# A change to a kernel

A Trainium2 kernel in raw Bass. Each change is traced through the code before it is run; then its result is given, and at the end why.

## The inputs

From the reference program:

~~~python
kernel_name = 'mk_perceiver_d1_seqx_r2_40a6de'
~~~

The reference program's inputs, by name, type and shape:

~~~text
x: float32 [4, 128, 512]
ctx_1024: float32 [4, 2048, 512]
L0_xattn_Wq: float32 [512, 512]
L0_xattn_bq: float32 [512]
L0_xattn_Wk: float32 [512, 512]
L0_xattn_bk: float32 [512]
L0_xattn_Wv: float32 [512, 512]
L0_xattn_bv: float32 [512]
L0_xattn_Wo: float32 [512, 512]
L0_xattn_bo: float32 [512]
L0_attn_Wq: float32 [512, 512]
L0_attn_Wk: float32 [512, 512]
L0_attn_Wv: float32 [512, 512]
L0_attn_Eq: float32 [129, 32]
L0_attn_Ek: float32 [129, 32]
L0_attn_Ev: float32 [129, 32]
L0_ffn_Wq: float32 [512, 512]
L0_ffn_bq: float32 [512]
L0_ffn_Wk: float32 [512, 512]
L0_ffn_bk: float32 [512]
L0_ffn_Wv: float32 [512, 512]
L0_ffn_bv: float32 [512]
L0_ffn_Wp: float32 [512, 512]
L0_ffn_bp: float32 [512]
L0_ffn_Wr: float32 [15, 512]
L0_ffn_br: float32 [15]
L0_ffn_Ws: float32 [2, 512]
L0_ffn_bs: float32 [2]
L0_ffn_temperature: float32 [16, 1, 1]
L0_ffn_query_embedding: float32 [16, 1, 32]
~~~

## The kernel

This version passes the check below. Parts that the changes do not touch are left out, as marked.

~~~python
from contextlib import ExitStack
import concourse.bass as bass
import numpy as np
from concourse import mybir
F32 = mybir.dt.float32
F32R = mybir.dt.float32r
ACT = mybir.ActivationFunctionType
ALU = mybir.AluOpType
AX = mybir.AxisListType
P = 128
B = 4
D = 512
C = D // P
H = 16
HD = D // H
J = P // HD
# ... lines 17 to 22 left out
LB = 16
LG = P // LB
WIN = P + LB - 1
ROWS = J * WIN
RUN = ROWS - LB + 1
PITCH = ROWS + LB + 4
GROUP = B * LB * PITCH - LB
SIDE = B * LB
# ... lines 31 to 33 left out
SCALE = float(HD) ** -0.5
def program(nc, a, out):
    with ExitStack() as ctx:
# ... lines 37 to 47 left out
        blocks = sb("blocks", [P, G, J, P])
# ... lines 49 to 66 left out
        ev_rel = extra[:, :].rearrange("p (l d) -> p l d", d=HD)
# ... lines 68 to 71 left out
        tab = sb("tab", [P, 3, 2 * P])
# ... lines 73 to 82 left out
        w_gate = sb("w_gate", [P, C, HD])
# ... lines 84 to 88 left out
        ps = ctx.enter_context(nc.psum_tensor("ps", [P, 8, 512], F32))
# ... lines 90 to 133 left out
        def ln_bank(k, b):
            return (b, LN_BANKS[b], (4, 5, 6, 0)[b])[k]
        def ln_source(k, b):
            return (x_res[:, b, :], ps[:, OUT_BANKS[b], :], ps[:, b, :])[k]
        wq_raw, wk_raw, wv_raw = (half(0, 16 * n, 16 * n + 16) for n in range(3))
        pos_w = tab[:, 2, :]
        k_lb = v_buf[:, 0].rearrange("p b n -> p (b n)").rearrange("p (h l b) -> p h l b", h=C, b=B)
        q_lb = k_t[:, :, :].rearrange("p h (l b) -> p h l b", b=B)
        def q_rows(hg):
            spare, at = (extra, B * ROWS) if hg < 2 else (flat, 6 * B * ROWS)
            return spare[:, at + hg % 2 * D:at + hg % 2 * D + D]
        def k_rows(hg):
            return v_buf[:, 1, hg, :]
        def by_row(t):
            return t.rearrange("p l b -> p b l")
        scratch = nc.dram_tensor("rel_scratch", (2, C, LG * GROUP), F32, kind="Internal").ap()
        ring = blocks[:, :].rearrange("p g j q -> p (g j q)")
        flat = s_buf[:, :, :, :].rearrange("p n h q -> p (n h q)")
        def staged(n):
            base = (n + 2) % SLOTS * SLOT
            return ring[:, base:base + 2 * ROWS].rearrange("p (g j w) -> p g j w", g=2, j=J)
        def slot_landed(engine, *slots):
            for slot in slots:
                n = (slot - 2) % SLOTS
                engine.wait_ge(s[f"rel_out_{n}"], 32 * len(range(n, NROUND, SLOTS)))
        def rows_of(t):
# ... lines 160 to 162 left out
        def rq_part(u):
            slot = u % 3
            if slot == 2:
                return rows_of(extra[:, 0:B * ROWS])
            return rows_of(flat[:, (C + slot) * B * ROWS:(C + slot + 1) * B * ROWS])
        def heads(t):
            return t.rearrange("p b (j w) -> p b j w", j=J)[:, :, :, 0:P]
        lg_all = flat[:, 0:G * ROWS].rearrange("p (u b j w) -> p u b j w", u=C, b=B, j=J)[:, :, :, :, 0:P]
        def lg(u):
            return flat[:, u * B * ROWS:(u + 1) * B * ROWS].rearrange("p (n w) -> p n w", w=WIN)[:, :, 0:P]
        ev_rows = v_buf[:, 1]
        def per_head(t, b):
            return t[:, :].rearrange("p (c b j o) -> p b c j o", c=C, b=B, o=1)[:, b].broadcast_to([P, C, J, HD])
        def by_head(t):
            return t.rearrange("p (c j d) -> p c j d", c=C, j=J)
# ... lines 178 to 186 left out
        names = """x_in_0 x_in_1 x_in_2 x_in_3 wq_in wk_in wv_in cols_in bv_in bo_in tab_in ctx_in_0 ctx_in_1 ctx_hi ctx_lo wq_split xq_split wkv_hi wkv_lo wraw_in wodd_in wsplit_hi wsplit_lo wo_lo wq2_lo
# ... lines 188 to 192 left out
            zero_done wkb_ev_in kf_evac kr_evac qr_evac q2_psum q2_evac k2_psum v2_psum v2_evac rel_psum rq_evac rk_evac
# ... lines 194 to 204 left out
        WEIGHTS = [("Wo1", "kv_psum", k_step(T - 1, C - 1) + 1), ("Wk2", "kv_psum", 8 * T), ("Wq2", "wo_psum", B), ("Wv2", "k2_psum", C),
                   ("Wq3", "q2_psum", C), ("Wk3", "v2_psum", B), ("Wv3", "q3_psum", B), ("Wp3", "k3_psum", C)]
        @block.sync
        def _(sp):
            def load(dst, src, name):
                sp.dma_start(dst, src).then_inc(s[name], 16)
            first, rest = slice(0, C // 2), slice(C // 2, C)
# ... lines 212 to 219 left out
            load(tab[:, :, 0:2 * P - 1], a["RelTab"], "tab_in")
# ... lines 221 to 223 left out
            def ctx_load(t):
                if t >= 2:
                    sp.wait_ge(s["ctx_hi"], C * (t - 1))
                    sp.wait_ge(s["ctx_lo"], C * (t - 1))
# ... lines 228 to 235 left out
            def weight_load(n):
                if n < 2:
                    sp.wait_ge(s["ctx_hi"], C * (T - 1 + n))
                    sp.wait_ge(s["ctx_lo"], C * (T - 1 + n))
                elif n == 3:
                    sp.wait_ge(s["av_done"], C * T)
                    sp.wait_ge(s["wsplit_hi"], 2)
                else:
                    sp.wait_ge(s["wo_lo" if n == 2 else "wsplit_lo"], C if n == 2 else n - 1)
                if n == 4:
                    sp.wait_ge(s["wq2_lo"], 1)
# ... lines 247 to 253 stand in the diff
                    src = staged(n)[side * SIDE:(side + 1) * SIDE]
                    load(dst, src.rearrange("p g j w -> p g (j w)"), f"rel_out_{n % SLOTS}")
            def rel_load(kind, u):
                for n in (4 * u + 2 * kind, 4 * u + 2 * kind + 1):
                    sp.wait_ge(s[f"rel_out_{n % SLOTS}"], 32 * (n // SLOTS + 1))
                first = (u + kind * C) * LG * GROUP + LB - 1
                rows = bass.AP(scratch.tensor, first, [[B * PITCH - 1, P], [PITCH, B], [1, RUN]])
                if kind and u == C - 1:
                    sp.wait_ge(s["wsplit_lo"], 3)
                dst = rk_part(u) if kind else rq_part(u)
                load(dst[:, :, 0:RUN], rows, f"rk_in_{u}" if kind else f"rq_in_{u}")
# ... lines 265 to 268 left out
            for u in range(C):
                if u == 3:
                    sp.wait_ge(s["lg_psum"], 1)
# ... lines 272 to 280 left out
            sp.wait_ge(s["lg_psum"], 3)
            load(ev_rel, a["EvRel"], "wkb_ev_in")
            weight_load(5)
            sp.wait_ge(s["ev2"], 4)
            load(bias3, a["bias3"].rearrange("(o n) e -> o n e", o=1).broadcast_to([P, 3, D]), "ctxb_b3_in")
            weight_load(6)
            weight_load(7)
            for b in range(B):
                sp.wait_ge(s["fin_done"], b + 1)
                sp.dma_start(out[b], x_res[:, b, :]).then_inc(s["out_done"], 16)
            sp.wait_ge(s["out_done"], 16 * B)
        @block.tensor
        def _(pe):
            mm = nc.tensor.matmul
# ... lines 295 to 297 left out
                pe.wait_ge(s["ln_done"], B * k + b + 1)
                for c in range(C):
                    last = nc.tensor.transpose(ps[:, ln_bank(k, b), c * P:(c + 1) * P], y[:, b, c * P:(c + 1) * P], ident[:])
                last.then_inc(s["tr_done"], 1)
            def proj_t(slot, bank, done, hg, low_ready=None, x_parts=x_parts):
                for n, (u, v) in enumerate(PARTS):
                    if n == 2 and low_ready is not None:
                        pe.wait_ge(s[low_ready[0]], low_ready[1])
                    for c in range(C):
# ... lines 307 to 318 stand in the diff
                    if n == 2 and low_ready is not None:
                        pe.wait_ge(s[low_ready[0]], low_ready[1])
                    for c in range(C):
                        last = mm(ps[:, bank, :], x_parts[u][:, c, b * P:(b + 1) * P], w_parts[v][:, slot, c, :],
                                  start=n + c == 0, stop=n == 2 and c == C - 1)
                last.then_inc(done, 1)
            def residual_in(b):
                if b == 0:
                    pe.wait_ge(s["xb_done"], 1)
                    pe.wait_ge(s["kv_evac"], 8 * T)
                elif b == 1:
                    pe.wait_ge(s["attn_dve"], T + 2)
                mm(ps[:, OUT_BANKS[b], :], ident[:], x_res[:, b, :], start=True, stop=False, skip_group_check=True)
            def out_term(b, c, u, v, last):
                return mm(ps[:, OUT_BANKS[b], :], ctx_parts[1][u][:, c, b * P:(b + 1) * P], w_parts[v][:, 0, c, :],
                          start=False, stop=last, skip_group_check=True)
# ... lines 335 to 351 left out
            def out_proj(slot, bank, done, b, x_parts=x_parts, low_ready=None):
                for n, (u, v) in enumerate(PARTS):
                    if n == 2 and low_ready is not None:
                        pe.wait_ge(s[low_ready], b + 1)
                    for c in range(C):
                        last = mm(ps[:, bank, :], x_parts[u][:, b, c * P:(c + 1) * P], w_parts[v][:, slot, c, :],
                                  start=n + c == 0, stop=n == 2 and c == C - 1)
                last.then_inc(done, 1)
            def weight_ready(n):
                pe.wait_ge(s["wsplit_lo"], n)
            def project_k(t, i, products=slice(0, 3 * C)):
# ... lines 363 to 371 left out
                for n in range(3 * C)[products]:
# ... lines 373 to 375 left out
                    last = mm(ps[:, k_bank(t, i), :], w_parts[v][:, 0, n % C, i * P:(i + 1) * P],
                              ctx_parts[t % 2][u][:, n % C, :], start=n == 0, stop=n == 3 * C - 1, skip_group_check=True)
                if products.stop == 3 * C:
                    last.then_inc(s["kv_psum"], 1)
            def project_v(t, b, products=slice(0, 3 * C)):
# ... lines 381 to 386 left out
                elif (t, b) == (T - 1, 3):
                    pe.wait_ge(s["kv_evac"], v_step(t, 1) + 1)
                elif v_bank(t, b) == 4:
                    pe.wait_ge(s["kv_evac"], v_step(t, b))
                elif v_bank(t, b) == 6:
# ... lines 392 to 394 left out
                for n in range(3 * C)[products]:
                    u, v = PARTS[n // C]
                    last = mm(ps[:, v_bank(t, b), :], ctx_parts[t % 2][u][:, n % C, b * P:(b + 1) * P],
                              w_parts[v][:, 1, n % C, :], start=n == 0, stop=n == 3 * C - 1, skip_group_check=True)
                if products.stop == 3 * C:
                    last.then_inc(s["kv_psum"], 1)
            def score(t, w):
# ... lines 402 to 411 left out
                for b in range(B):
                    for j in range(J):
                        rows, keys = slice(j * HD, (j + 1) * HD), slice(b * P, (b + 1) * P)
                        pair = ps[:, j, :].rearrange("p (i q v) -> p i q v", i=2, v=2)[:, b // 2, :, b % 2]
                        last = mm(pair, k_t[rows, w, keys], q_t[rows, w, keys], start=True, stop=True, skip_group_check=True)
                last.then_inc(s["s_psum"], 1)
            def attend(t, w):
# ... lines 419 to 424 left out
                elif w < 3:
# ... lines 426 to 431 left out
                bank = av_bank(t, w)
                probs = piece(t, 2 * w, 2).rearrange("p e (u i q v) -> p (e u) i q v", u=2, i=2, v=2)
                for b in range(B):
                    for j in range(J):
                        h = w * J + j
                        last = mm(ps[j * HD:(j + 1) * HD, bank, b * P:(b + 1) * P], v_of(t)[:, b, h * HD:(h + 1) * HD],
                                  probs[:, j, b // 2, :, b % 2], start=b == 0 and (opens or t == 0),
                                  stop=opens or t == T - 1, skip_group_check=True)
# ... lines 440 to 442 left out
            def head_sums(n):
                for p in range(n):
                    pe.wait_ge(s["exp_done"], 8 * (T - 1) + p + 1)
                    for u in range(2):
                        last = mm(ps[:, 1, :], ident[:], piece(T - 1, p)[:, 0, u * D:(u + 1) * D], start=p + u == 0,
                                  stop=p == n - 1 and u == 1, skip_group_check=True)
                last.then_inc(s["s_psum"], 1)
            def keep_warm(bank, n):
                for _ in range(n):
                    mm(ps[:, bank, 0:P], ident[:], ident[:], start=True, stop=True, skip_group_check=True)
            def first_keys(k, n):
# ... lines 454 to 457 left out
                elif v:
# ... lines 459 to 461 left out
                for hg in range(C):
                    for c in (2 * k, 2 * k + 1):
                        last = mm(ps[:, k_bank(0, hg), :], w_parts[v][:, 0, c, hg * P:(hg + 1) * P], x_parts[u][:, c, :],
                                  start=(k, n, c) == (0, 0, 0), stop=(k, n, c) == (1, 2, C - 1), skip_group_check=True)
                    if (k, n) == (1, 2):
                        last.then_inc(s["kv_psum"], 1)
            def query(hg, n):
# ... lines 469 to 477 left out
                elif v:
# ... lines 479 to 481 left out
                for c in range(C):
                    last = mm(ps[:, q_bank(hg), :], (wq_hi, wq_lo)[v][:, c, hg * P:(hg + 1) * P], (xq_hi, xq_lo)[u][:, c, :],
                              start=n == 0 and c == 0, stop=n == 1 and c == C - 1, skip_group_check=True)
# ... lines 485 to 502 left out
            mm(ps[:, 0, 0:2 * P - 1], r_all[0:HD, :], pos_w[0:HD, 0:2 * P - 1], start=True,
               stop=True).then_inc(s["pos_psum"], 1)
            query(0, 1)
            def gather(w):
# ... lines 507 to 509 left out
                mm(ps[:, av_bank(T - 2, w), :], ident[:], acc[:, w // 2, :], start=True, stop=False, skip_group_check=True)
# ... lines 511 to 515 left out
            project_v(0, 0, slice(0, AHEAD))
            score(0, C - 1)
            project_v(0, 0, slice(AHEAD, 3 * C))
# ... lines 519 to 522 left out
            for t in range(2, T):
                last_tile = t == T - 1
                project_k(t, 0, slice(0 if t == 2 else AHEAD, 3 * C))
# ... lines 526 to 531 left out
                project_k(t, 2, slice(0, AHEAD))
                score(t, 1)
                project_k(t, 2, slice(AHEAD, 3 * C))
# ... lines 535 to 543 left out
                else:
                    project_k(t + 1, 0, slice(0, AHEAD))
# ... lines 546 to 575 left out
            def first_keys2():
                weight_ready(1)
                pe.wait_ge(s["x1_done"], 1)
                for part in range(2):
                    pe.wait_ge(s["x_hi_done"], 2 * C + 2 * part + 2)
                    cols_b = slice(2 * part * P, 2 * part * P + 2 * P)
                    for v in range(2):
                        for c in range(C):
                            mm(ps[:, 4, cols_b], w_parts[v][:, 1, c, 0:P], x_hi[:, c, cols_b],
                               start=part + v + c == 0, stop=False, skip_group_check=True)
                pe.wait_ge(s["x_lo_done"], 2 * C)
                for c in range(C):
# ... lines 588 to 633 stand in the diff
            def logits(u):
                pe.wait_ge(s[f"rq_in_{u}"], 16)
                if u == 0:
                    pe.wait_ge(s["kr_evac"], C)
                else:
                    pe.wait_ge(s["lg_done"], u)
                for j in (0, 2, 3, 1):
                    if u == 0 and j == 1:
                        pe.wait_ge(s["qr_evac"], C)
                    for b in range(B):
                        mm(ps[:, 4 + j, b * P:(b + 1) * P], heads(rq_part(u))[:, b, j, :], ident[:],
                           start=b == 0, stop=False, is_transpose=True, skip_group_check=True)
                for b in range(B):
                    for j in range(J):
                        rows = slice(j * HD, (j + 1) * HD)
                        last = mm(ps[:, 4 + j, b * P:(b + 1) * P], q_rows(u)[rows, b * P:(b + 1) * P],
                                  k_rows(u)[rows, b * P:(b + 1) * P], start=False, stop=True, skip_group_check=True)
                last.then_inc(s["lg_psum"], 1)
            def attention_t(u, batches=range(B)):
# ... lines 653 to 657 left out
                elif u == 2:
                    pe.wait_ge(s["v2_evac"], 3)
                elif u == C - 1:
                    pe.wait_ge(s["lg_done"], C + 1)
                for b in batches:
                    if u in (1, 2):
                        pe.wait_ge(s["at_done"], B * (u - 1) + b + 1)
                        if (u, b) == (1, 1):
                            pe.wait_ge(s["v2_evac"], 2)
                    if u == C - 1:
                        pe.wait_ge(s["exp2"], C + b)
                    for j in range(J):
# ... lines 670 to 682 stand in the diff
            logits(0)
            for n in range(14, 16):
                relative(n)
            logits(1)
            values2(0, 0)
            attention_t(0)
            logits(2)
            values2(1, 1)
            attention_t(1)
# ... lines 692 to 695 left out
            def attend2(hg):
                for b in range(B):
                    if hg == C - 1:
                        pe.wait_ge(s["at_done"], 3 * B + b + 1)
                    for j in range(J):
                        part = slice((hg * J + j) * HD, (hg * J + j + 1) * HD)
                        last = mm(ps[j * HD:(j + 1) * HD, b, hg * P:(hg + 1) * P], v_buf[:, 1, b, part],
                                  probs_t(hg)[:, b, j, :], start=hg == 0, stop=hg == C - 1, skip_group_check=True)
# ... lines 704 to 713 left out
            def attended_t(b):
                pe.wait_ge(s["av2_evac"], b + 1)
                for hg in range(C):
                    last = mm(ps[:, b, hg * P:(hg + 1) * P], k_t[:, b, hg * P:(hg + 1) * P], ident[:],
                              start=hg == 0, stop=False, is_transpose=True, skip_group_check=True)
                last.then_inc(s["av2_t"], 1)
            pe.wait_ge(s["wkb_ev_in"], 32)
            for bank in range(4):
                if bank == 1:
                    for b in range(B):
                        attended_t(b)
                for n in range(8):
                    for i in range(4):
                        l = i * HD + bank * 8 + n
                        last = mm(ps[i * HD:(i + 1) * HD, 4 + bank, n * 64:(n + 1) * 64], ev_rel[:, l, :],
                                  blocks[:, :, :, l].rearrange("p (u b) j -> p b u j", u=C), start=n == 0, stop=n == 7,
                                  skip_group_check=True)
                last.then_inc(s["ev2"], 1)
            def queries3(b):
                if b == 0:
                    weight_ready(4)
                for n, (u, v) in enumerate(PARTS):
# ... lines 736 to 743 left out
                    for c in range(C):
                        last = mm(ps[:, THIRD_BANKS[b], :], x_parts[u][:, c, b * P:(b + 1) * P], w_parts[v][:, 0, c, :],
                                  start=n + c == 0, stop=n == 2 and c == C - 1, skip_group_check=True)
                last.then_inc(s["q3_psum"], 1)
            def table_values(b):
                pe.wait_ge(s["av2_done"], b + 1)
                pe.wait_ge(s["ev_mul"], b + 1)
                mm(ps[:, b, :], ident[:], ev_rows[:, b, :], start=False, stop=True,
                   skip_group_check=True).then_inc(s["x2_psum"], 1)
            def add_zeros(n):
                for _ in range(n):
                    mm(ps[:, B - 1, 0:P], m_all[:], ident[:], start=False, stop=False, skip_group_check=True)
# ... lines 756 to 784 left out
            def logits3(u):
# ... lines 786 to 791 left out
                for b in range(B):
                    for j in range(J):
                        rows = slice(j * HD, (j + 1) * HD)
                        cols_b = slice(b * P, (b + 1) * P)
                        last = mm(ps[:, j, cols_b], q3_t[rows, u, cols_b], k_t[rows, u, cols_b], start=True, stop=True,
                                  skip_group_check=True)
                last.then_inc(s["lg3_psum"], 1)
            def attention3_t(u, batches=range(B)):
                pe.wait_ge(s["exp3"], u + 1)
                for b in batches:
# ... lines 802 to 805 left out
                    for j in range(J):
                        last = nc.tensor.transpose(ps[:, THIRD_BANKS[b], j * P:(j + 1) * P], lg3(u)[:, b * J + j, :], ident[:])
                    last.then_inc(s["at3_psum"], 1)
            def values3_sum(u):
# ... lines 810 to 813 left out
                for b in range(B):
                    for j in range(J):
                        h = u * J + j
                        last = mm(ps[j * HD:(j + 1) * HD, b, u * P:(u + 1) * P], v_buf[:, 1, b, h * HD:(h + 1) * HD],
                                  probs_t(u)[:, b, j, :], start=u == 0, stop=u == C - 1, skip_group_check=True)
                    if u == C - 1:
                        last.then_inc(s["av3"], 1)
            def gates():
                pe.wait_ge(s["ot3_done"], B)
                for hg in range(C):
                    for b in range(B):
                        last = mm(ps[b * HD:(b + 1) * HD, THIRD_BANKS[0], 0:P], w_gate[:, hg, :],
                                  k_t[:, b, hg * P:(hg + 1) * P], start=hg == 0, stop=hg == C - 1, skip_group_check=True)
# ... lines 827 to 871 left out
        def _(act):
            copy = nc.scalar.copy
# ... lines 874 to 876 left out
            def weight_hi(n):
                if n == 1:
                    act.wait_ge(s["wodd_in"], 16)
                elif n == 3:
# ... lines 881 to 884 left out
                copy(w_hi[:, n % 2], weight_raw(n)).then_inc(s["wsplit_hi"], 1)
            def ctx_split(t, b):
# ... lines 887 to 890 left out
                rows = slice(b * P, (b + 1) * P)
                copy(ctx_parts[t % 2][0][:, :, rows], raw_of(t)[:, :, rows]).then_inc(s["ctx_hi"], 1)
# ... lines 893 to 898 left out
            def v_copy(t, b):
# ... lines 900 to 902 left out
                elif t >= 2:
                    act.wait_ge(s["av_done"], C * (t - 1))
                copy(v_of(t)[:, b, :], ps[:, v_bank(t, b), :]).then_inc(s["kv_evac"], 1)
            def s_copy(t, w):
# ... lines 907 to 909 left out
                for u in range(2):
                    copy(piece(t, 2 * w + u).rearrange("p e (u n) -> p (e u) n", u=2),
                         ps[:, 2 * u:2 * u + 2, :]).then_inc(s["s_evac"], 1)
            def late_copy(t, w):
# ... lines 914 to 916 left out
                copy((late if t > 0 else acc)[:, w // 2, :], ps[:, av_bank(t, w), :]).then_inc(s["late_evac"], 1)
# ... lines 918 to 926 left out
            def first_weight_hi(k, name):
                part = slice(2 * k, 2 * k + 2)
                act.wait_ge(s[name], 16)
                copy(w_hi[:, 0, part], wk_raw[:, part]).then_inc(s["wkv_hi"], 1)
            def first_ctx_hi(k, name):
                act.wait_ge(s[name], 16)
                for c in (2 * k, 2 * k + 1):
                    copy(x_hi[:, c, :], raw[:, c, :]).then_inc(s["ctx_hi"], 1)
            def query_hi(b):
                act.wait_ge(s["tr_done"], b + 1)
                copy(xq_hi[:, :, b * P:(b + 1) * P],
# ... lines 938 to 953 left out
            copy(wq_hi[:, 0:2], wq_raw[:, 0:2]).then_inc(s["wq_split"], 1)
# ... lines 955 to 1022 left out
            def split_hi(k, b):
# ... lines 1024 to 1026 left out
                copy(x_hi[:, :, b * P:(b + 1) * P],
# ... lines 1028 to 1033 left out
            for c in range(C):
                act.wait_ge(s["av_done"], C * (T - 1) + c + 1)
                copy(odd_hi[:, c, :], ps[:, av_bank(T - 1, c), :]).then_inc(s["x_hi_done"], 1)
            def residual1(b):
                act.wait_ge(s["ln_done"], B + b + 1)
                copy(x_res[:, b, :], ps[:, OUT_BANKS[b], :]).then_inc(s["x1_done"], 1)
            for b in range(B - 1):
                ln_std(1, b)
                residual1(b)
            ln_std(1, B - 1)
            for b in range(B):
                split_hi(1, b)
# ... lines 1046 to 1060 stand in the diff
            def exp2(u):
                if u < C - 1:
                    act.wait_ge(s["sub2"], u + 1)
                    nc.scalar.activation(lg(u), lg(u), ACT.Exp, scale=SCALE).then_inc(s["exp2"], 1)
                    return
                for b in range(B):
                    if b % 2 == 0:
                        act.wait_ge(s["sub2"], C + b // 2)
                    for n in range(b * J, b * J + J):
                        last = nc.scalar.activation(lg(u)[:, n, :], lg(u)[:, n, :], ACT.Exp, scale=SCALE,
                                                    bias=rmax[:, u * H + n:u * H + n + 1])
                    last.then_inc(s["exp2"], 1)
            def at_copy(u):
                base = 0 if u < C - 1 else 4
                slot_landed(act, *((0, 1), (2, 3), (4,), (5,))[u])
                for b in range(B):
                    act.wait_ge(s["at_psum"], B * u + b + 1)
                    copy(probs_t(u)[:, b], ps[:, base + b, :].rearrange("p (j l) -> p j l", j=J)).then_inc(s["at_done"], 1)
            keys2(0)
# ... lines 1080 to 1087 stand in the diff
            relative(15)
            exp2(0)
            values2(0, 0)
            at_copy(0)
            exp2(1)
            values2(1, 1)
            at_copy(1)
            values2(2, 0)
            exp2(2)
            at_copy(2)
# ... lines 1098 to 1100 left out
            for b in range(B):
                act.wait_ge(s["av2"], b + 1)
                copy(k_t[:, b, :], ps[:, b, :]).then_inc(s["av2_evac"], 1)
            weight_hi(5)
            def residual2(b):
                act.wait_ge(s["ln_done"], 2 * B + b + 1)
                copy(x_res[:, b, :], ps[:, b, :]).then_inc(s["x2_done"], 1)
# ... lines 1108 to 1133 left out
            def at3_copy(u):
                for b in range(B):
                    act.wait_ge(s["at3_psum"], B * u + b + 1)
                    copy(probs_t(u)[:, b], ps[:, THIRD_BANKS[b], :].rearrange("p (j q) -> p j q", j=J)).then_inc(s["at3_done"], 1)
# ... lines 1138 to 1158 left out
            for b in range(B):
                act.wait_ge(s["av3"], b + 1)
                copy(k_t[:, b, :], ps[:, b, :]).then_inc(s["ot3_evac"], 1)
            for b in range(B):
                act.wait_ge(s["ot3_done"], b + 1)
                copy(x_hi[:, b, :], k_t[:, b, :]).then_inc(s["ot3_hi"], 1)
# ... lines 1165 to 1167 left out
        def _(pool):
# ... lines 1169 to 1181 left out
            def v_bias(t, b):
                pool.wait_ge(s["kv_evac"], v_step(t, b) + 1)
                v = v_of(t)[:, b, :]
                pool.tensor_tensor(v, v, bv_all, ALU.add).then_inc(s["v_ready"], 1)
            def ctx_split(t, b):
                pool.wait_ge(s["ctx_hi"], B * t + b + 1)
                rows = slice(b * P, (b + 1) * P)
                hi, lo = ctx_parts[t % 2]
                pool.tensor_tensor(lo[:, :, rows], raw_of(t)[:, :, rows], hi[:, :, rows],
# ... lines 1191 to 1194 left out
            def out_weight_lo(c):
                pool.wait_ge(s["wsplit_hi"], 1)
                done = pool.tensor_tensor(w_lo[:, 0, c], raw[:, c], w_hi[:, 0, c], ALU.subtract)
                done.then_inc(s["wo_lo"], 1)
            def spread(t, n):
                return t[:, :].rearrange("p (o q u) -> p o q u", o=1, u=1).broadcast_to([P, n, P, 2])
            def pairs(t, p, n):
                return piece(t, p, n).rearrange("p e (u q v) -> p (e u) q v", q=P, v=2)
            def subtract(t):
                pool.wait_ge(s["m_done"], 2 * t + 1)
                part = pairs(t, 6, 2)
                pool.tensor_tensor(part, part, spread(m_all, 8), ALU.subtract).then_inc(s["sub_pool"], 1)
            def normalise(t, first=8 - POOL_PIECES, end=8):
                pool.wait_ge(s["r_done"], 2 * t + 1)
                for p in range(first, end):
                    part = pairs(t, p, 1)
                    pool.tensor_tensor(part, part, spread(r_all, 4), ALU.mult).then_inc(s["attn_pool"], 1)
            def late_add(t, w):
# ... lines 1213 to 1216 left out
                pool.tensor_tensor(acc[:, n, :], acc[:, n, :], late[:, n, :], ALU.add).then_inc(s["acc_done"], 1)
# ... lines 1218 to 1221 left out
            bo = bo_all.rearrange("p (o e) -> p o e", o=1).broadcast_to([P, B, D])
            pool.tensor_tensor(x_res[:], x_res[:], bo, ALU.add).then_inc(s["xb_done"], 1)
            for t in range(T):
                if 1 <= t < T - 1:
                    normalise(t - 1)
                elif t == T - 1:
# ... lines 1228 to 1267 left out
            bp = bias3[:, 2:3, :].broadcast_to([P, B, D])
            pool.tensor_tensor(x_res[:], x_res[:], bp, ALU.add).then_inc(s["xp_done"], 1)
# ... lines 1270 to 1273 left out
        def _(dve):
# ... lines 1275 to 1286 left out
            def split_lo(k, b):
                dve.wait_ge(s["x_hi_done"], B * (k + 1) + b + 1)
                cols_b = slice(b * P, (b + 1) * P)
# ... lines 1290 to 1295 left out
            def first_weight_lo(k):
                part = slice(2 * k, 2 * k + 2)
                dve.wait_ge(s["wkv_hi"], k + 1)
                tt(w_lo[:, 0, part], wk_raw[:, part], w_hi[:, 0, part], ALU.subtract).then_inc(s["wkv_lo"], 1)
# ... lines 1300 to 1315 left out
            for b in range(B):
                dve.wait_ge(s["x_hi_done"], b + 1)
                cols_b = slice(b * P, (b + 1) * P)
# ... lines 1319 to 1322 left out
            tt(pos_w[0:HD, 0:2 * P - 1], tab[0:HD, 1, 0:2 * P - 1], tab[0:HD, 2, 0:2 * P - 1],
# ... lines 1324 to 1329 left out
            nc.vector.tensor_copy(pos_w[0:SIDE, 0:2 * P - 1], ps[0:SIDE, 0, 0:2 * P - 1]).then_inc(s["pos_done"], 1)
            nc.vector.tensor_copy(pos_w[SIDE:P, LB:2 * P - 1], ps[SIDE:P, 0, 0:2 * P - 1 - LB]).then_inc(s["pos_done"], 1)
# ... lines 1332 to 1340 left out
            def pairs(t, p, n):
# ... lines 1342 to 1362 left out
            def subtract(t):
                dve.wait_ge(s["m_done"], 2 * t + 2)
                for u in range(3):
                    part = pairs(t, 2 * u, 2)
                    tt(part, part, m_wide.broadcast_to([P, 8, P, 2]), ALU.subtract).then_inc(s["sub_dve"], 1)
            def total(t, k):
# ... lines 1369 to 1372 left out
                nc.vector.tensor_reduce(r_ps if k == 0 else z_next[:, k % 2, :], over_pairs(t, p, n), AX.XY,
                                        ALU.add).then_inc(s["sum_done"], 1)
            def inverse(t):
                dve.wait_ge(s["sum_done"], 3 * t + 2)
                tt(r_ps, r_ps, z_next[:, 1, :], ALU.add).then_inc(s["z_steps"], 1)
# ... lines 1378 to 1380 left out
                tt(r_ps, r_ps, z_next[:, 0, :], ALU.add).then_inc(s["z_steps"], 1)
# ... lines 1382 to 1387 left out
            def inverse_last():
                t = T - 1
                dve.wait_ge(s["sum_done"], 3 * t + 2)
                tt(r_ps, r_ps, z_next[:, 1, :], ALU.add).then_inc(s["z_steps"], 1)
                total(t, 2)
                dve.wait_ge(s["s_psum"], C * T + 1)
                nc.vector.tensor_reduce(m_next[:, 0, :], ps[:, 1, :].rearrange("p (u q v) -> p q u v", u=2, v=2), AX.XY,
                                        ALU.add).then_inc(s["sum_done"], 1)
                dve.wait_ge(s["sum_done"], 3 * t + 3)
                dve.wait_ge(s["z_steps"], 2 * t + 1)
                tt(r_ps, r_ps, z_next[:, 0, :], ALU.add).then_inc(s["z_steps"], 1)
                dve.wait_ge(s["sum_done"], 3 * t + 4)
                dve.wait_ge(s["z_steps"], 2 * t + 2)
                tt(r_ps, r_ps, m_next[:, 0, :], ALU.add).then_inc(s["z_steps"], 1)
# ... lines 1402 to 1406 left out
            def normalise(t):
                dve.wait_ge(s["r_done"], 2 * t + 2)
                for p, n in ((0, 2),) if t < T - 1 else ((0, 2), (2, 2), (4, 2)):
                    part = pairs(t, p, n)
                    tt(part, part, r_wide.broadcast_to([P, 4 * n, P, 2]), ALU.mult).then_inc(s["attn_dve"], 1)
# ... lines 1412 to 1442 left out
            for b in range(B):
                moments1(b)
                normalised(1, b)
            for b in range(B):
                split_lo(1, b)
            dve.wait_ge(s["wsplit_hi"], 3)
            tt(w_lo[:, 0, 2:4], raw[:, 2:4], w_hi[:, 0, 2:4], ALU.subtract).then_inc(s["wq2_lo"], 1)
            dve.wait_ge(s["soft_act"], 2)
            nc.vector.scalar_tensor_tensor(soft[:, 0], temp[:], 0.0, soft[:, 2], ALU.max, ALU.add).then_inc(s["soft_dve"], 1)
# ... lines 1452 to 1465 stand in the diff
                dve.wait_ge(s["lg_psum"], u + 1)
                dve.wait_ge(s[f"rk_in_{u}"], 16)
                part = heads(rk_part(u))
                tt(part, ps[:, 4:8, :].rearrange("p j (b m) -> p b j m", b=B), part, ALU.add).then_inc(s["lg_done"], 1)
            def softmax2(u):
                dve.wait_ge(s["lg_done"], u + 1)
                nc.vector.tensor_reduce(rmax[:, u * H:(u + 1) * H], lg(u), AX.X, ALU.max).then_inc(s["max2"], 1)
                dve.wait_ge(s["max2"], u + 1)
                tt(lg(u), lg(u), keys(rmax, u), ALU.subtract).then_inc(s["sub2"], 1)
            def softmax2_last(n):
                u = C - 1
                part = heads(rk_part(u))[:, 2 * n:2 * n + 2]
                tt(part, ps[:, 4:8, :].rearrange("p j (b m) -> p b j m", b=B)[:, 2 * n:2 * n + 2], part,
                   ALU.add).then_inc(s["lg_done"], 1)
                dve.wait_ge(s["lg_done"], C + n)
                top = rmax[:, u * H + 8 * n:u * H + 8 * n + 8]
                nc.vector.tensor_reduce(top, lg(u)[:, 8 * n:8 * n + 8], AX.X, ALU.max).then_inc(s["max2"], 1)
                dve.wait_ge(s["max2"], C + n)
                nc.vector.tensor_scalar(top, top, -SCALE, None, ALU.mult).then_inc(s["sub2"], 1)
            def total2(u):
# ... lines 1486 to 1499 stand in the diff
                if hg < C - 1:
                    query_rows(hg)
            for u in range(C - 1):
                add2(u)
                softmax2(u)
            total2(0)
            dve.wait_ge(s["lg_psum"], C)
            dve.wait_ge(s["rk_in_3"], 16)
            softmax2_last(0)
            softmax2_last(1)
            dve.wait_ge(s["v2_psum"], B)
            nc.vector.tensor_copy(v_buf[:, 1, B - 1, :], ps[:, 1, :]).then_inc(s["v2_dve"], 1)
            for u in range(1, C):
                total2(u)
            dve.wait_ge(s["sum2"], C)
            nc.vector.reciprocal(rinv[:], rsum[:]).then_inc(s["rinv2"], 1)
            dve.wait_ge(s["rinv2"], 1)
            dve.wait_ge(s["x1_done"], B)
            for b in range(B):
# ... lines 1519 to 1521 left out
                tt(ps[:, b, :], ps[:, b, :], x_res[:, b, :], ALU.add).then_inc(s["av2_done"], 1)
            def ev_transpose(b):
                if b == 0:
                    dve.wait_ge(s["ev2"], 4)
                cols_ev = ps[:, 4:8, :].rearrange("p a n -> p (a n)").rearrange("p (l n) -> p n l", l=HD)
                nc.vector.transpose(ev_rows[:, b, :].rearrange("p (n d) -> p n d", d=HD),
# ... lines 1528 to 1544 left out
            def bias_q3(b):
                dve.wait_ge(s["q3_psum"], b + 1)
                tt(q3[:, b, :], ps[:, THIRD_BANKS[b], :], bias3[:, 0, :], ALU.add).then_inc(s["q3_bias"], 1)
            def squares3(b):
                dve.wait_ge(s["q3_sq"], b + 1)
                nc.vector.tensor_reduce(rsum[:, b * H:(b + 1) * H], sq3[:, b, :].rearrange("p (h d) -> p h d", d=HD), AX.X,
                                        ALU.add).then_inc(s["q3_ss"], 1)
            def bias_v3(b):
                dve.wait_ge(s["v3_psum"], b + 1)
                tt(v_buf[:, 1, b, :], ps[:, THIRD_BANKS[b], :], bias3[:, 1, :], ALU.add).then_inc(s["v3_done"], 1)
            def softmax3(u):
                dve.wait_ge(s["lg3_psum"], u + 1)
                part = ps[:, 0:J, :].rearrange("p j (b m) -> p b j m", b=B)
                top = rmax[:, u * H:(u + 1) * H]
                nc.vector.tensor_reduce(top.rearrange("p (b j) -> p b j", b=B), part, AX.X, ALU.max).then_inc(s["max3"], 1)
                dve.wait_ge(s["max3"], u + 1)
                wide = top.rearrange("p (b j o) -> p b j o", b=B, o=1).broadcast_to([P, B, J, P])
                tt(lg3(u).rearrange("p (b j) m -> p b j m", b=B), part, wide, ALU.subtract).then_inc(s["sub3"], 1)
            def total3(u):
                dve.wait_ge(s["exp3"], u + 1)
                nc.vector.tensor_reduce(rsum[:, u * H:(u + 1) * H], lg3(u), AX.X, ALU.add).then_inc(s["sum3"], 1)
# ... lines 1566 to 1584 left out
            tt(r3.rearrange("p (b h) -> p b h", b=B), rinv[:, :].rearrange("p (b h) -> p b h", b=B),
               soft[:, 0:1, 0:H].broadcast_to([P, B, H]), ALU.mult).then_inc(s["q3_rsp"], 1)
            dve.wait_ge(s["q3_rsp"], 2)
            for b in range(B):
                dst = q3[:, b, :].rearrange("p (h d) -> p h d", d=HD)
                tt(dst, dst, r3[:, b * H:(b + 1) * H].rearrange("p (h o) -> p h o", o=1).broadcast_to([P, H, HD]),
                   ALU.mult).then_inc(s["q3_done"], 1)
            dve.wait_ge(s["qe_done"], 1)
            for hg in (2, 3):
                dve.wait_ge(s["q3t_psum"], hg + 1)
                nc.vector.tensor_scalar(q3_t[:, hg, :], ps[:, hg, :], cols[:, 3, hg:hg + 1], None,
                                        ALU.add).then_inc(s["q3t_dve"], 1)
# ... lines 1597 to 1623 left out
            tt(gate[:], ps[:, THIRD_BANKS[1], 0:P].rearrange("p (b g) -> p b g", b=B)[:, :, 0:NG],
               b_gate[:, :].rearrange("p (o g) -> p o g", o=1).broadcast_to([P, B, NG]), ALU.add).then_inc(s["g_bias"], 1)
# ... lines 1626 to 1630 left out
            tt(routed, routed, gtmp[:, :, 0:1].broadcast_to([P, B, NR]), ALU.subtract).then_inc(s["g_sub"], 1)
            tt(shared, shared, gtmp[:, :, 1:2].broadcast_to([P, B, 2]), ALU.subtract).then_inc(s["g_sub"], 1)
# ... lines 1633 to 1635 left out
            nc.vector.tensor_reduce(gtmp[:, :, 2], routed, AX.X, ALU.add).then_inc(s["g_steps"], 1)
            nc.vector.tensor_reduce(gtmp[:, :, 3], shared, AX.X, ALU.add).then_inc(s["g_steps"], 1)
            dve.wait_ge(s["g_top"], B)
            nc.vector.tensor_reduce(gtmp[:, :, 4], top8[:, :, 0:3], AX.X, ALU.add).then_inc(s["g_steps"], 1)
# ... lines 1640 to 1642 left out
            tt(shared, shared, gtmp[:, :, 3:4].broadcast_to([P, B, 2]), ALU.mult).then_inc(s["g_steps"], 1)
# ... lines 1644 to 1646 left out
            tt(gtmp[:, :, 5], gate[:, :, NR], gate[:, :, NR + 1], ALU.add).then_inc(s["g_steps"], 1)
# ... lines 1648 to 1653 left out
            tt(rstd[:], gtmp[:, :, 6], gtmp[:, :, 7], ALU.add).then_inc(s["g_steps"], 1)
            dve.wait_ge(s["g_steps"], 10)
            dve.wait_ge(s["xp_done"], 1)
            for b in range(B):
                dve.wait_ge(s["y_psum"], b + 1)
                nc.vector.scalar_tensor_tensor(x_res[:, b, :], ps[:, b, :], rstd[:, b:b + 1], x_res[:, b, :],
                                               ALU.mult, ALU.add).then_inc(s["fin_done"], 1)
def kernel(**inputs):
# ... lines 1662 to 1668 left out
    arrays = {
# ... lines 1670 to 1677 left out
        "RelTab": np.tile(np.stack([f["L0_attn_Ek"][np.clip(127 - span, -64, 64) + 64].T,
                                    f["L0_attn_Eq"][np.clip(span - 127, -64, 64) + 64].T,
                                    f["L0_attn_Ek"][np.clip(span - 127, -64, 64) + 64].T], axis=1), (J, 1, 1)),
        "Wq3": chunks(f["L0_ffn_Wq"].T), "Wk3": chunks(f["L0_ffn_Wk"].T), "Wv3": chunks(f["L0_ffn_Wv"].T),
        "Wp3": chunks(f["L0_ffn_Wp"].T),
        "Wg": chunks(np.concatenate([f["L0_ffn_Wr"], f["L0_ffn_Ws"], np.zeros((HD - NG, D), np.float32)]).T),
        "bg": np.concatenate([f["L0_ffn_br"], f["L0_ffn_bs"]]),
        "temp": f["L0_ffn_temperature"].reshape(H),
        "temp_rows": np.repeat(f["L0_ffn_temperature"].reshape(C, J), HD, axis=1).T,
# ... lines 1687 to 1690 left out
    aps = {k: nc.dram_tensor("in_" + k, v.shape, mybir.dt.from_np(v.dtype), kind="ExternalInput").ap()
           for k, v in arrays.items()}
    out = nc.dram_tensor("out", (B, P, D), F32, kind="ExternalOutput").ap()
# ... lines 1694 to 1696 left out
~~~

## The check

Each version is built for the chip and then run in the instruction-level simulator with its race detector on. The run must end, and the outputs must be finite and agree with the reference within bounds. A version can fail by a data race, a semaphore race, a deadlock, NaN or inf, wrong values, a read of memory that it has not written, or a refusal by the build. The simulator fills memory that was never written with NaN and refuses most reads of bytes that still belong to an earlier tile.

## Change 1, to the kernel above

~~~diff
--- before.py
+++ after.py
@@ -247,7 +247,7 @@
                 load(weight_raw(n), a[WEIGHTS[n][0]], "wodd_in" if n in (1, 3) else "wraw_in")
             def rel_store(n):
                 kind = n // 2 % 2
-                sp.wait_ge(s["rk_evac" if kind else "rq_evac"], n // 4 * 2 + n % 2 + 1)
+                sp.wait_ge(s["rk_evac" if kind else "rq_evac"], 2 * (n // 4 * 2 + n % 2 + 1))
                 first = (n // 4 + kind * C) * LG * GROUP + 4 * (n % 2) * GROUP
                 for side in range(2):
                     dst = bass.AP(scratch.tensor, first + side * GROUP, [[PITCH, SIDE], [2 * GROUP, 2], [1, ROWS]])
@@ -307,12 +307,12 @@
                         last = mm(ps[:, bank, :], w_parts[v][:, slot, c, hg * P:(hg + 1) * P], x_parts[u][:, c, :],
                                   start=n + c == 0, stop=n == 2 and c == C - 1)
                 last.then_inc(done, 1)
-            def proj_half(slot, bank, done, hg, k):
+            def proj_part(slot, bank, done, hg, k, of):
                 terms = [(u, v, c) for u, v in PARTS for c in range(C)]
-                for u, v, c in terms[6 * k:6 * k + 6]:
+                for u, v, c in terms[len(terms) * k // of:len(terms) * (k + 1) // of]:
                     last = mm(ps[:, bank, :], w_parts[v][:, slot, c, hg * P:(hg + 1) * P], x_parts[u][:, c, :],
                               start=(u, v, c) == terms[0], stop=(u, v, c) == terms[-1], skip_group_check=True)
-                if k == 1:
+                if k == of - 1:
                     last.then_inc(done, 1)
             def proj_n(slot, bank, done, b, x_parts=x_parts, low_ready=None):
                 for n, (u, v) in enumerate(PARTS):
@@ -588,46 +588,46 @@
                     last = mm(ps[:, 4, :], w_hi[:, 1, c, 0:P], x_lo[:, c, :], start=False, stop=c == C - 1,
                               skip_group_check=True)
                 last.then_inc(s["k2_psum"], 1)
-            def keys2(hg, k):
+            def keys2(hg, k, of=2):
                 if k == 0:
-                    pe.wait_ge(s["kf_evac"], hg)
+                    pe.wait_ge(s["kf_evac"], 2 * hg)
                     pe.wait_ge(s["kr_evac"], hg)
-                proj_half(1, 4, s["k2_psum"], hg, k)
-            def queries2(hg, k):
+                proj_part(1, 4, s["k2_psum"], hg, k, of)
+            def queries2(hg, k, of=2):
                 if k == 0 and hg > 0:
-                    pe.wait_ge(s["q2_evac"], hg)
+                    pe.wait_ge(s["q2_evac"], 2 * hg)
                     pe.wait_ge(s["qr_evac"], hg)
                 if k == 0 and hg == 0:
                     weight_ready(2)
                     pe.wait_ge(s["wq2_lo"], 1)
                     pe.wait_ge(s["x1_done"], 2)
-                proj_half(0, 5, s["q2_psum"], hg, k)
-            def relative(n):
+                proj_part(0, 5, s["q2_psum"], hg, k, of)
+            def relative_half(n, g):
                 hg, kind, part = n // 4, n // 2 % 2, n % 2
                 rows_lb, table = (q_lb, 0) if kind else (k_lb, 1)
                 if n == 0:
                     pe.wait_ge(s["x1_done"], B)
-                elif n % 4 in (1, 2):
-                    pe.wait_ge(s["rq_evac"], 2 * hg + n % 4)
                 else:
-                    pe.wait_ge(s["rk_evac"], 2 * ((n - 1) // 4) + (1 if n % 4 == 3 else 2))
-                if part == 0:
-                    pe.wait_ge(s["q2_evac" if kind else "kf_evac"], hg + 1)
+                    before = (n - 1) // 4 * 2 + (n - 1) % 2
+                    pe.wait_ge(s["rk_evac" if (n - 1) // 2 % 2 else "rq_evac"], 2 * before + g + 1)
+                pe.wait_ge(s["q2_evac" if kind else "kf_evac"], 2 * hg + part + 1)
+                for side in range(2):
+                    for j in range(J):
+                        r = 4 * part + 2 * g + side
+                        rows = slice(j * HD, (j + 1) * HD)
+                        group = rows_lb[rows, hg, r * LB:(r + 1) * LB, :].rearrange("p l b -> p (l b)")
+                        window = P - LB * (r + 1)
+                        last = mm(ps[side * SIDE:(side + 1) * SIDE, j, g * WIN:(g + 1) * WIN], group,
+                                  tab[rows, table, window:window + WIN], start=True, stop=True, skip_group_check=True)
+                last.then_inc(s["rel_psum"], 1)
+            def relative(n):
                 for g in range(2):
-                    for side in range(2):
-                        for j in range(J):
-                            r = 4 * part + 2 * g + side
-                            rows = slice(j * HD, (j + 1) * HD)
-                            group = rows_lb[rows, hg, r * LB:(r + 1) * LB, :].rearrange("p l b -> p (l b)")
-                            window = P - LB * (r + 1)
-                            last = mm(ps[side * SIDE:(side + 1) * SIDE, j, g * WIN:(g + 1) * WIN], group,
-                                      tab[rows, table, window:window + WIN], start=True, stop=True, skip_group_check=True)
-                last.then_inc(s["rel_psum"], 1)
+                    relative_half(n, g)
             def values2(b, bank):
                 if b == 0:
                     weight_ready(3)
                 if b == 0:
-                    pe.wait_ge(s["rk_evac"], 2 * C)
+                    pe.wait_ge(s["rk_evac"], 4 * C)
                 else:
                     pe.wait_ge(s["at_done"], (2, B + 1, 2 * B + 2)[b - 1])
                 proj_n(1, bank, s["v2_psum"], b)
@@ -670,13 +670,23 @@
                         last = nc.tensor.transpose(ps[:, base + b, j * P:(j + 1) * P], lg_all[:, u, b, j, :], ident[:])
                     last.then_inc(s["at_psum"], 1)
             first_keys2()
-            for k in range(2):
-                queries2(0, k)
-                relative(k)
+            queries2(0, 0, 4)
+            relative(0)
+            for g in range(2):
+                queries2(0, 1 + g, 4)
+                relative_half(1, g)
+            queries2(0, 3, 4)
             for hg in range(1, C):
-                for k in range(2):
-                    keys2(hg, k)
-                    relative(4 * hg - 2 + k)
+                if hg == 1:
+                    for k in range(2):
+                        keys2(1, k, 4)
+                        relative(2 + k)
+                    for k in range(2, 4):
+                        keys2(1, k, 4)
+                else:
+                    for k in range(2):
+                        keys2(hg, k)
+                        relative(4 * hg - 2 + k)
                 for k in range(2):
                     queries2(hg, k)
                     relative(4 * hg + k)
@@ -1046,15 +1056,20 @@
             residual1(B - 1)
             def keys2(hg):
                 act.wait_ge(s["k2_psum"], hg + 1)
-                copy(by_row(k_lb[:, hg]), ps[:, 4, :].rearrange("p (b l) -> p b l", b=B)).then_inc(s["kf_evac"], 1)
+                for rows in (slice(0, SIDE), slice(SIDE, P)):
+                    copy(by_row(k_lb[:, hg, rows]),
+                         ps[:, 4, :].rearrange("p (b l) -> p b l", b=B)[:, :, rows]).then_inc(s["kf_evac"], 1)
             def queries2(hg):
                 act.wait_ge(s["q2_psum"], hg + 1)
-                copy(by_row(q_lb[:, hg]), ps[:, 5, :].rearrange("p (b l) -> p b l", b=B)).then_inc(s["q2_evac"], 1)
+                for rows in (slice(0, SIDE), slice(SIDE, P)):
+                    copy(by_row(q_lb[:, hg, rows]),
+                         ps[:, 5, :].rearrange("p (b l) -> p b l", b=B)[:, :, rows]).then_inc(s["q2_evac"], 1)
             def relative(n):
-                act.wait_ge(s["rel_psum"], n + 1)
                 if n >= SLOTS:
                     act.wait_ge(s[f"rel_out_{n % SLOTS}"], 32 * (n // SLOTS))
-                copy(staged(n), ps[:, 0:J, 0:2 * WIN].rearrange("p j (g w) -> p g j w", g=2)).then_inc(s["rk_evac"], 1)
+                for g in range(2):
+                    act.wait_ge(s["rel_psum"], 2 * n + g + 1)
+                    copy(staged(n)[:, g], ps[:, 0:J, g * WIN:(g + 1) * WIN]).then_inc(s["rk_evac"], 1)
             def values2(b, bank):
                 act.wait_ge(s["v2_psum"], b + 1)
                 copy(v_buf[:, 1, b, :], ps[:, bank, :]).then_inc(s["v2_evac"], 1)
@@ -1080,8 +1095,11 @@
             queries2(0)
             for hg in range(1, C):
                 relative(4 * hg - 2)
-                keys2(hg)
+                if hg > 1:
+                    keys2(hg)
                 relative(4 * hg - 1)
+                if hg == 1:
+                    keys2(hg)
                 queries2(hg)
             weight_hi(3)
             relative(14)
@@ -1452,14 +1470,13 @@
             dve.wait_ge(s["soft_dve"], 2)
             tt(cols[:, 3, :], cols[:, 3, :], soft[:, 0, H:H + C], ALU.mult).then_inc(s["qe_done"], 1)
             def relative(n):
-                dve.wait_ge(s["rel_psum"], n + 1)
                 if n >= SLOTS:
                     dve.wait_ge(s[f"rel_out_{n % SLOTS}"], 32 * (n // SLOTS))
                 for g in range(2):
+                    dve.wait_ge(s["rel_psum"], 2 * n + g + 1)
                     window = P - LB * (n % 2 * 4 + 2 * g + 1)
                     p_w = pos_w[:, window:window + WIN].rearrange("p (o w) -> p o w", o=1).broadcast_to([P, J, WIN])
-                    done = tt(staged(n)[:, g], ps[:, 0:J, g * WIN:(g + 1) * WIN], p_w, ALU.add)
-                done.then_inc(s["rq_evac"], 1)
+                    tt(staged(n)[:, g], ps[:, 0:J, g * WIN:(g + 1) * WIN], p_w, ALU.add).then_inc(s["rq_evac"], 1)
             def keys(t, b):
                 return t[:, b * H:(b + 1) * H].rearrange("p (h o) -> p h o", o=1).broadcast_to([P, H, P])
             def add2(u):
@@ -1486,14 +1503,17 @@
                 dve.wait_ge(s["exp2"], u + 1 if u < C - 1 else C - 1 + B)
                 nc.vector.tensor_reduce(rsum[:, u * H:(u + 1) * H], lg(u), AX.X, ALU.add).then_inc(s["sum2"], 1)
             def query_rows(hg):
-                dve.wait_ge(s["q2_evac"], hg + 1)
+                dve.wait_ge(s["q2_evac"], 2 * hg + 2)
                 nc.vector.tensor_copy(q_rows(hg), ps[:, 5, :]).then_inc(s["qr_evac"], 1)
             def key_rows(hg):
-                dve.wait_ge(s["kf_evac"], hg + 1)
+                dve.wait_ge(s["kf_evac"], 2 * hg + 2)
                 nc.vector.tensor_copy(k_rows(hg), ps[:, 4, :]).then_inc(s["kr_evac"], 1)
             for hg in range(C):
-                key_rows(hg)
+                if hg > 0:
+                    key_rows(hg)
                 relative(4 * hg)
+                if hg == 0:
+                    key_rows(hg)
                 if hg == C - 1:
                     query_rows(hg)
                 relative(4 * hg + 1)
~~~

### Trace

1. Hunks in order.
   - `rel_store`: the wait value doubles on `rq_evac`/`rk_evac`.
   - `proj_half` becomes `proj_part(..., k, of)`, slicing 12 terms, with `done` raised at `k == of - 1`.
   - PE `keys2`/`queries2`: `kf_evac`/`q2_evac` thresholds double (banks 4 and 5). `relative` becomes two `relative_half(n, g)` into `ps[..., 0..3, g * WIN:(g + 1) * WIN]`, each raising `rel_psum`. `values2` waits `rk_evac` 4C.
   - PE main loop: quarter parts for `queries2(0)` and `keys2(1)`, interleaved with relative products.
   - ACT: `keys2`/`queries2` copy in two row halves, two increments each. `relative` copies per half.
   - ACT order: `keys2(1)` moves after `relative(3)`.
   - DVE: `relative` waits and increments per half. `query_rows`/`key_rows` thresholds double. `key_rows(0)` moves after `relative(0)`.

2. Does `rel_store` wait for the right staged data? For n=0 the value is 2, n=1 gives 4, n=4 gives 2*(2+0+1)=6, n=13 gives 2*(6+1+1)=16. DVE handles n%4 in {0,1}, raising 2 each, so n=13 is its eighth and reaches 16. For n=15 on `rk_evac` the value is also 16, the eighth ACT step. Each value means both halves of that step are staged, so the store is closed.

3. `proj_part` slices: with `of=4`, `terms[12*k//4:12*(k+1)//4]` gives 0:3, 3:6, 6:9, 9:12. With `of=2` it gives 0:6 and 6:12. The first term carries `start`, the last `stop`. Bank 5 accumulates across `relative(0)` and halves of `relative(1)`, which write banks 0 to 3 only, so the `first_mm` clear of their banks leaves bank 5 alone. The accumulation group survives.

4. `keys2`/`queries2` evacuation. ACT copies `k_lb[:, hg, 0:64]`, then 64:128, reading matching l ranges of bank 4 for every b. `relative_half` with part 0 uses r = 0..3, hence l 0..63, and waits `2 * hg + 1`; part 1 uses r = 4..7, l 64..127, and waits `2 * hg + 2`. The half read is the half written. SIDE = 4*16 = 64, so the split matches. DVE `key_rows` waits `2 * hg + 2`, after both ACT reads of bank 4, and `queries2(hg)` on PE waits `2 * hg` plus `qr_evac`. Banks 4 and 5 keep one user at a time.

5. Can the reordering deadlock?
   - Start: PE raises `k2_psum` 1 and ACT `keys2(0)` raises `kf_evac` to 2. PE runs (0,0), (0,1). DVE runs `relative(0)` without needing `key_rows(0)`. PE (1,0) needs `rq_evac` 1 and `kf_evac` 2; (1,1) needs `rq_evac` 2.
   - hg=1: PE `keys2(1,0)` needs `kf_evac` 2 and `kr_evac` 1, the latter from DVE after `relative(0)`. `relative(2)` needs `rq_evac` 3, 4 and `q2_evac` 1; ACT `queries2(0)` follows the quarter that raises `q2_psum`. `relative(3)` needs `rk_evac` 1, 2 from ACT `relative(2)`. Only afterwards does PE finish `k2_psum` 2, and ACT takes `keys2(1)` after `relative(3)`, so the orders agree.
   - Middle: `relative(6)` needs n-1=5, before=3, so `rq_evac` 7, 8. ACT order is `relative(6)`, `keys2(2)`, `relative(7)`; PE raises `k2_psum` 3 before `relative(7)`.
   - Last: `relative(15)` needs before=(14//4)*2+0=6, so `rk_evac` 13, 14. DVE at hg=3 takes `query_rows(3)` before `relative(13)`; PE raises `q2_psum` 4 before `relative(13)`.
   No cycle appears in these printed lines.

6. Counts on `rel_psum`: two per n, with DVE or ACT waiting `2 * n + g + 1`. PE matmuls complete in order, so value 2n+1 means half 0 of n is done. Every increment to this semaphore is from PE, hence each wait has a single meaning. Likewise `rq_evac` rises only from DVE and `rk_evac` only from ACT.

7. Do the new half steps keep PE out of the banks that an evacuation is reading? Take n=0. After (0,0), `last.then_inc(s["rel_psum"], 1)` raises 1. DVE passes `dve.wait_ge(s["rel_psum"], 2 * n + g + 1)` with value 1 and reads `ps[:, 0:J, 0:143]`: banks 0, 1, 2, 3, all 128 partitions. PE meanwhile goes to (0,1). Its waits are `x1_done` B and `kf_evac` 1, both already met for (0,0). It writes banks 0 to 3 at columns 143:286, partitions 0:64 and then 64:128. Nothing orders these writes against the DVE read of the same banks.

8. Do disjoint columns close that? The bytes are disjoint, since 286 columns sit in one 512-column bank. The Trainium skill's PSUM page says a TensorE write and a VectorE read of one bank and 32-partition quadrant at once raise `PSUM_COLLISION` even at disjoint columns, and that guarding must be by bank and quadrant. Each side half covers two quadrants, and the DVE read covers all four, so the quadrants coincide too. Disjoint columns give no protection.

9. The following step repeats it. (1,0) waits `rq_evac` >= 2*0+0+1 = 1, which means only half 0 of n=0 was read; DVE may still read `ps[:, 0:J, 143:286]` while PE writes columns 0:143 of the same banks. For n=3, (3,0) waits `rk_evac` 1 while ACT may be copying half 1 of n=2. The removed code held this shut: PE raised `rel_psum` once after both halves, and its next step waited for a count raised after both DVE reads, or the single ACT copy. Those two orderings went with the change. The surrounding code treats a bank as one unit even for reads: `key_rows` waits for ACT's `kf_evac` before DVE reads bank 4.

10. Remaining places. `values2(0, 0)` waits `rk_evac` 16, all ACT halves, so bank 0 is free. `staged(n)` reuse still waits `rel_out`, once per n, before either half. ACT's `staged(n)[:, g]` is [P, J, WIN] against a matching PSUM [P, J, WIN] view. Operands are legal: PSUM fp32 reads and SBUF writes, with one PSUM input for the DVE add.

11. Weighing: values, counts and progress hold. The fault is the unordered use of banks 0 to 3 by PE writes and DVE or ACT reads. It is first met at n=0, where half 1 has no wait at all against the read of half 0, and it recurs at each later step. The remaining doubt is whether the race check tracks whole banks rather than bytes. The forecast is a data race in the form of a PSUM bank conflict.

Verdict before the run: it fails with a data race (chance of passing: 20 in 100).

### Result

The version failed with a data race.

~~~text
PsumBankConflict: PSUM bank conflict (core 0): DVE READ(ps) and the earlier PE WRITE(ps) both use PSUM bank 0, partitions 0-31, and nothing orders them: the earlier instruction is PE instruction #3779 and engine DVE is only synchronized with PE instructions through #3778.
Prior Instruction I-4626 :  PE Matmult wait:S[kf_evac]>=1 out=[dt.float32@ps_set+143:[[4096, 64], [1, 143]]] in=[dt.float32@tab_set+336:[[768, 32], [1, 143]], dt.float32@v_buf_set+128:[[4096, 32], [1, 64]]] start_tensor_calc=True stop_tensor_calc=True tile_size=(32, 64) tile_position=(0, 0) 
Current Instruction I-8862 : DVE TensorTensor wait:S[rel_psum]>=1 out=[dt.float32@blocks_set+2544:[[8192, 128], [1, 572]]] in=[dt.float32@ps_set:[[4096, 128], [512, 4], [1, 143]], dt.float32@tab_set+624:[[768, 128], [0, 4], [1, 143]]] op=AluOpType.add  update:S[rq_evac]++1
~~~

## Trying a fix

Step 7 found this: after `rel_psum` 1, the DVE add on `ps_set` columns 0:143 of banks 0-3 runs unordered against PE #3779, waiting on `kf_evac` 1 and writing `ps_set+143`. Both touch bank 0, partitions 0-31. The halves need disjoint banks, for ACT's steps too.

~~~diff
--- before.py
+++ after.py
@@ -612,11 +612,11 @@
                     pe.wait_ge(s["rk_evac" if (n - 1) // 2 % 2 else "rq_evac"], 2 * before + g + 1)
                 pe.wait_ge(s["q2_evac" if kind else "kf_evac"], 2 * hg + part + 1)
-                for side in range(2):
-                    for j in range(J):
-                        r = 4 * part + 2 * g + side
+                for r in range(4 * part, 4 * part + 4):
+                    for j in (2 * g, 2 * g + 1):
+                        side, pane = r % 2, r // 2 % 2
                         rows = slice(j * HD, (j + 1) * HD)
                         group = rows_lb[rows, hg, r * LB:(r + 1) * LB, :].rearrange("p l b -> p (l b)")
                         window = P - LB * (r + 1)
-                        last = mm(ps[side * SIDE:(side + 1) * SIDE, j, g * WIN:(g + 1) * WIN], group,
+                        last = mm(ps[side * SIDE:(side + 1) * SIDE, j, pane * WIN:(pane + 1) * WIN], group,
                                   tab[rows, table, window:window + WIN], start=True, stop=True, skip_group_check=True)
                 last.then_inc(s["rel_psum"], 1)
@@ -1070,5 +1070,6 @@
                 for g in range(2):
                     act.wait_ge(s["rel_psum"], 2 * n + g + 1)
-                    copy(staged(n)[:, g], ps[:, 0:J, g * WIN:(g + 1) * WIN]).then_inc(s["rk_evac"], 1)
+                    copy(staged(n)[:, :, 2 * g:2 * g + 2],
+                         ps[:, 2 * g:2 * g + 2, 0:2 * WIN].rearrange("p j (g w) -> p g j w", g=2)).then_inc(s["rk_evac"], 1)
             def values2(b, bank):
                 act.wait_ge(s["v2_psum"], b + 1)
@@ -1475,7 +1476,10 @@
                 for g in range(2):
                     dve.wait_ge(s["rel_psum"], 2 * n + g + 1)
-                    window = P - LB * (n % 2 * 4 + 2 * g + 1)
-                    p_w = pos_w[:, window:window + WIN].rearrange("p (o w) -> p o w", o=1).broadcast_to([P, J, WIN])
-                    tt(staged(n)[:, g], ps[:, 0:J, g * WIN:(g + 1) * WIN], p_w, ALU.add).then_inc(s["rq_evac"], 1)
+                    pair = slice(2 * g, 2 * g + 2)
+                    for pane in range(2):
+                        window = P - LB * (n % 2 * 4 + 2 * pane + 1)
+                        p_w = pos_w[:, window:window + WIN].rearrange("p (o w) -> p o w", o=1).broadcast_to([P, 2, WIN])
+                        done = tt(staged(n)[:, pane, pair], ps[:, pair, pane * WIN:(pane + 1) * WIN], p_w, ALU.add)
+                    done.then_inc(s["rq_evac"], 1)
             def keys(t, b):
                 return t[:, b * H:(b + 1) * H].rearrange("p (h o) -> p h o", o=1).broadcast_to([P, H, P])
~~~

Half 0 now owns banks 0 and 1, half 1 banks 2 and 3, and each half of the next step already waits for its own half's evacuation. Every `j` keeps its own bank, so row tiles never share one. Semaphore counts stay, and all 16 panes per step are still written and staged. The risks are a slip in the views or a fault elsewhere in the reordered loops that this conflict hid. Chance of passing: 85 in 100.

The patched version passed the check.

The pass confirms that giving each half its own bank pair removes the reported conflict; the patched version was not run on a chip. The patch cures the fault: half 1 may still run while half 0 is evacuated. It gives up the split by column group, so DVE `relative` makes four adds a step instead of two. The ACT copy was mended likewise, though no run tested that edit alone.

## Why change 1 failed

The rule is that two engines may not touch one PSUM bank and quadrant unordered, even at disjoint columns. The Trainium skill's PSUM page states it for the chip. Before the change, one `rel_psum` increment after both halves and a wait for the whole evacuation kept PE out. A chip would be harmed when the accesses overlap: that page reports `PSUM_COLLISION` and mostly wrong read data.

The trace in hindsight. The forecast was right. Step 7 decided it, naming the exact pair: the n=0, g=1 product writes against the DVE read released by `rel_psum` 1. Step 8 rejected disjoint columns as protection, and it holds.

The result settles the doubt in step 11: the checker tracks banks and partitions, since the columns reported do not overlap. Step 9's further conflicts, (1,0) against half 1 of n=0 and (3,0) against half 1 of n=2, were not reached by the failing run. The patched version has neither: (1,0) and (3,0) write banks 0 and 1, while half 1 of the step before is read from banks 2 and 3.

To carry over. When a change signals PSUM results in parts, check which banks and quadrants the producer writes next before the evacuation reports back. Keep the parts in different banks or different quadrants, or order the accesses by a wait; disjoint columns of one bank are not enough.
